# Reordering of the expert phase's normalise, transpose and routing steps, with the semaphore waits around them

A Trainium2 kernel in raw Bass, reviewed for correctness before it was run.

## The reference

~~~python
import numpy as np
import jax
import jax.numpy as jnp
def _softmax(x, axis=-1):
    return jax.nn.softmax(x, axis=axis)
def _gelu(x):
    return jax.nn.gelu(x, approximate=True)
def _silu(x):
    return jax.nn.silu(x)
def _sigmoid(x):
    return jax.nn.sigmoid(x)
def _layernorm(x, axis=-1, eps=1e-05):
    m = jnp.mean(x, axis=axis, keepdims=True)
    v = jnp.var(x, axis=axis, keepdims=True)
    return (x - m) / jnp.sqrt(v + eps)
def _scatter_add(tgt, idx, src, axis=0):
    return tgt.at[idx].add(src)
def _segment_sum(src, seg, n):
    return jax.ops.segment_sum(src, seg, n)
kernel_name = 'mk_seq_preln_d1_jaxref_r4_a92396'
def setup_inputs(seed: int=0):
    np.random.seed(seed)
    _w = jnp.asarray
    def _L0_attn_setup():
        import jax, jax.numpy as jnp
        import numpy as np
        B, N, D = (4, 512, 256)
        H = 16
        HD = D // H
        SCALE = 1.0 / HD
        NEG = -10000.0
        THETA = 10000.0
        def _rope(t):
            d, n = (t.shape[-1], t.shape[-2])
            inv_freq = 1.0 / THETA ** (jnp.arange(0, d, 2, dtype=jnp.float32) / d)
            ang = jnp.arange(n, dtype=jnp.float32)[:, None] * inv_freq[None, :]
            cos = jnp.repeat(jnp.cos(ang), 2, axis=-1)
            sin = jnp.repeat(jnp.sin(ang), 2, axis=-1)
            x1, x2 = (t[..., ::2], t[..., 1::2])
            rot = jnp.stack([-x2, x1], axis=-1).reshape(t.shape)
            return t * cos + rot * sin
        key = jax.random.key(seed)
        ks = jax.random.split(key, 6)
        s = (1.0 / D) ** 0.5
        return {'x': jax.random.normal(ks[0], (B, N, D), jnp.float32), 'Wq': jax.random.normal(ks[1], (D, D), jnp.float32) * s, 'Wk': jax.random.normal(ks[2], (D, D), jnp.float32) * s, 'Wv': jax.random.normal(ks[3], (D, D), jnp.float32) * s, 'Wo': jax.random.normal(ks[4], (D, D), jnp.float32) * s, 'bo': jnp.zeros((D,), jnp.float32)}
    _L0_attn_in = _L0_attn_setup()
    def _L0_ffn_setup():
        import jax, jax.numpy as jnp
        import numpy as np
        D_MODEL = 256
        D_FF = 1024
        N_EXPERTS = 8
        D_EXPERT = D_FF // N_EXPERTS
        TOP_K = 2
        LB_WEIGHT = 0.01
        B, S = (4, 512)
        def _top_k_softmax(logits, k):
            vals, _ = jax.lax.top_k(logits, k)
            thresh = vals[..., -1:]
            masked = jnp.where(logits >= thresh, logits, -jnp.inf)
            return jax.nn.softmax(masked, axis=-1)
        key = jax.random.key(seed)
        ks = jax.random.split(key, 8)
        x = jax.random.normal(ks[0], (B, S, D_MODEL), dtype=jnp.float32)
        w1 = jax.random.normal(ks[1], (N_EXPERTS, D_MODEL, D_EXPERT), dtype=jnp.float32) * (1.0 / np.sqrt(D_MODEL))
        b1 = jnp.zeros((N_EXPERTS, D_EXPERT), dtype=jnp.float32)
        w2 = jax.random.normal(ks[2], (N_EXPERTS, D_EXPERT, D_MODEL), dtype=jnp.float32) * (1.0 / np.sqrt(D_EXPERT))
        b2 = jnp.zeros((N_EXPERTS, D_MODEL), dtype=jnp.float32)
        centroids = jax.random.normal(ks[3], (N_EXPERTS, D_MODEL), dtype=jnp.float32) * 0.02
        w_route = jax.random.normal(ks[4], (N_EXPERTS, D_MODEL), dtype=jnp.float32) * (1.0 / np.sqrt(D_MODEL))
        return {'x': x, 'w1': w1, 'b1': b1, 'w2': w2, 'b2': b2, 'centroids': centroids, 'w_route': w_route}
    _L0_ffn_in = _L0_ffn_setup()
    _d = {'L0_attn_x': _L0_attn_in['x'], 'L0_attn_Wq': _L0_attn_in['Wq'], 'L0_attn_Wk': _L0_attn_in['Wk'], 'L0_attn_Wv': _L0_attn_in['Wv'], 'L0_attn_Wo': _L0_attn_in['Wo'], 'L0_attn_bo': _L0_attn_in['bo'], 'L0_ffn_w1': _L0_ffn_in['w1'], 'L0_ffn_b1': _L0_ffn_in['b1'], 'L0_ffn_w2': _L0_ffn_in['w2'], 'L0_ffn_b2': _L0_ffn_in['b2'], 'L0_ffn_centroids': _L0_ffn_in['centroids'], 'L0_ffn_w_route': _L0_ffn_in['w_route']}
    _x0 = _d['L0_attn_x']
    _d['L0_attn_x'] = jax.random.normal(jax.random.fold_in(jax.random.key(seed), 1), (4, 2048, 256), dtype=_x0.dtype)
    del _x0
    return _d
def reference(L0_attn_x, L0_attn_Wq, L0_attn_Wk, L0_attn_Wv, L0_attn_Wo, L0_attn_bo, L0_ffn_w1, L0_ffn_b1, L0_ffn_w2, L0_ffn_b2, L0_ffn_centroids, L0_ffn_w_route):
    def _L0_attn_ref(x, Wq, Wk, Wv, Wo, bo):
        import jax, jax.numpy as jnp
        import numpy as np
        B, N, D = (4, 512, 256)
        H = 16
        HD = D // H
        SCALE = 1.0 / HD
        NEG = -10000.0
        THETA = 10000.0
        def _rope(t):
            d, n = (t.shape[-1], t.shape[-2])
            inv_freq = 1.0 / THETA ** (jnp.arange(0, d, 2, dtype=jnp.float32) / d)
            ang = jnp.arange(n, dtype=jnp.float32)[:, None] * inv_freq[None, :]
            cos = jnp.repeat(jnp.cos(ang), 2, axis=-1)
            sin = jnp.repeat(jnp.sin(ang), 2, axis=-1)
            x1, x2 = (t[..., ::2], t[..., 1::2])
            rot = jnp.stack([-x2, x1], axis=-1).reshape(t.shape)
            return t * cos + rot * sin
        b, n, _ = x.shape
        q = (x @ Wq.T).reshape(b, n, H, HD).transpose(0, 2, 1, 3)
        k = (x @ Wk.T).reshape(b, n, H, HD).transpose(0, 2, 1, 3)
        v = (x @ Wv.T).reshape(b, n, H, HD).transpose(0, 2, 1, 3)
        q = _rope(q)
        k = _rope(k)
        i = jnp.arange(n)
        add_mask = jnp.where(i[:, None] >= i[None, :], 0.0, NEG).astype(x.dtype)
        scores = jnp.einsum('bhqd,bhkd->bhqk', q, k) * SCALE + add_mask
        attn = jax.nn.softmax(scores, axis=-1)
        out = jnp.einsum('bhqk,bhkd->bhqd', attn, v)
        out = out.transpose(0, 2, 1, 3).reshape(b, n, H * HD)
        return out @ Wo.T + bo
    def _L0_ffn_ref(x, w1, b1, w2, b2, centroids, w_route):
        import jax, jax.numpy as jnp
        import numpy as np
        D_MODEL = 256
        D_FF = 1024
        N_EXPERTS = 8
        D_EXPERT = D_FF // N_EXPERTS
        TOP_K = 2
        LB_WEIGHT = 0.01
        B, S = (4, 512)
        def _top_k_softmax(logits, k):
            vals, _ = jax.lax.top_k(logits, k)
            thresh = vals[..., -1:]
            masked = jnp.where(logits >= thresh, logits, -jnp.inf)
            return jax.nn.softmax(masked, axis=-1)
        eps = 1e-12
        x_norm = x / jnp.maximum(jnp.linalg.norm(x, axis=-1, keepdims=True), eps)
        c_norm = centroids / jnp.maximum(jnp.linalg.norm(centroids, axis=-1, keepdims=True), eps)
        cos_scores = jnp.einsum('bsd,ed->bse', x_norm, c_norm)
        route_scores = jnp.einsum('bsd,ed->bse', x, w_route)
        logits = cos_scores + route_scores
        gates = _top_k_softmax(logits, TOP_K)
        h = jax.nn.gelu(jnp.einsum('bsd,edh->bseh', x, w1) + b1, approximate=False)
        expert_out = jnp.einsum('bseh,ehd->bsed', h, w2) + b2
        out = jnp.einsum('bse,bsed->bsd', gates, expert_out)
        return out
    x = L0_attn_x
    x = x + _L0_attn_ref(_layernorm(x, axis=-1), L0_attn_Wq, L0_attn_Wk, L0_attn_Wv, L0_attn_Wo, L0_attn_bo)
    x = x + _L0_ffn_ref(_layernorm(x, axis=-1), L0_ffn_w1, L0_ffn_b1, L0_ffn_w2, L0_ffn_b2, L0_ffn_centroids, L0_ffn_w_route)
    return x
_drawn_inputs = setup_inputs
def setup_inputs(seed=0):
    import zlib
    import numpy as np
    out = dict(_drawn_inputs(seed))
    spreads = {'L0_attn_bo': (0.0, 0.1), 'L0_ffn_b1': (0.0, 0.1), 'L0_ffn_b2': (0.0, 0.1)}
    factors = {}
    for name, (base, spread) in spreads.items():
        noise = np.random.default_rng([zlib.crc32(name.encode()), seed]).standard_normal(out[name].shape)
        drawn = base * np.exp(spread * noise) if base else spread * noise
        out[name] = jnp.asarray(drawn.astype(out[name].dtype))
    for name, factor in factors.items():
        out[name] = (out[name] * factor).astype(out[name].dtype)
    return out
~~~

## The kernel before

This version passed the check below.

Parts that the change does not touch are left out, as marked.

~~~python
from contextlib import ExitStack
import concourse.bass as bass
from concourse import mybir
F32 = mybir.dt.float32
BF16 = mybir.dt.bfloat16
F32R = mybir.dt.float32r
I32 = mybir.dt.int32
ALU = mybir.AluOpType
ACT = mybir.ActivationFunctionType
AX = mybir.AxisListType
P = 128
B, N, D = 4, 2048, 256
H, HD = 16, 16
E, F = 8, 128
CH = 512
NC = N // CH
NCH = B * NC
TT = CH // P
KD = D // P
JH = 4
NG = H // JH
NKB = N // P
R = 6
QPART = (0, 0, 1, 1, 0, 2)
KPART = (0, 1, 0, 1, 2, 0)
PRODUCTS = ((0, 0), (0, 1), (1, 0))
SCORE_BOUND = 60.0
WEIGHT_BOUND = 1e6
LEAD = 2
def done(n):
    return n + 1 + LEAD
def two_before(n):
# ... lines 33 to 38 left out
def layer_kernel(nc, x, wqkv, wo, bo, w1, b1, w2, b2, lowest, cent, wr, cos, sin, tri, causal, head_mask, ident, out):
    ctx = ExitStack()
    with ctx:
        def sb(name, shape, dt=F32):
            return ctx.enter_context(nc.sbuf_tensor(name, shape, dt))
        def sem(name):
            return ctx.enter_context(nc.semaphore(name))
        parts_dram = nc.dram_tensor("parts_dram", (3, 2, B, D, N), BF16, kind="Internal").ap()
        v_dram = nc.dram_tensor("v_dram", (B, P, NG, NKB, JH * 2 * HD), F32, kind="Internal").ap()
        att_dram = nc.dram_tensor("att_dram", (NCH, D, CH), F32, kind="Internal").ap()
        bank = ctx.enter_context(nc.psum_tensor("bank", [P, 8, CH], F32))
# ... lines 50 to 71 left out
HEADS_WORDS = JH * N + NKB * JH * 2 * HD
# ... lines 73 to 79 left out
LOADS = 2 * R + 1
# ... lines 81 to 88 left out
def project(nc, ctx, x, wqkv, cos, sin, head_mask, ident_sb, bank, parts_dram, v_dram, heads, bounded):
    def sb(name, shape, dt=F32):
        return ctx.enter_context(nc.sbuf_tensor(name, shape, dt))
    def sem(name):
        return ctx.enter_context(nc.semaphore(name))
    NT = 2 * KD
# ... lines 95 to 136 left out
    xnT_high_ready = sem("a_xnT_high_ready")
    xnT_ready = sem("a_xnT_ready")
    w_high_ready = sem("a_w_high_ready")
    w_ready = sem("a_w_ready")
# ... lines 141 to 151 left out
    LN_STEPS, ROPE_STEPS = 2, 2
    def over_chunks(body, meanwhile=None):
        def run(eng):
# ... lines 155 to 157 left out
            for c in range(NC):
                body(eng, B - 1, c, NC - 1 - c)
                if c == 1 and meanwhile:
                    meanwhile(eng)
        return run
    def halves(b, c):
        return b * (NC // 2) + c // 2 + 1
    with nc.Block() as block:
        @block.sync
        def _(sp):
# ... lines 168 to 175 left out
            sp.dma_start(head_sb[:], head_mask).then_inc(head_loaded, 16)
            sp.wait_ge(xn_ready, 1 + LEAD)
            load_x(2, 0)
            def preload(sp):
# ... lines 180 to 183 left out
            def body(sp, b, c, ahead):
                n, u = b * NC + c, c % 2
                if ahead >= 3:
                    wait_alone(sp, xn_ready, done(n) + 1, passed)
                    load_x(n + 3, 1 - u)
                wait_alone(sp, v_ready, done(n), passed)
                for t in range(TT):
                    sp.dma_start(v_dram[bass.ds(b, 1), :, :, c * TT + t, :].rearrange("o p g r -> p (o g) r"),
                                 v_sb[u][:, t].rearrange("p (g j) r -> p g (j r)", g=NG)).then_inc(v_stored[u], 16)
                for q in range(2):
                    wait_alone(sp, part2_ready, done(n) * 2 - 1 + q, passed)
                    for i in range(3):
                        sp.dma_start(parts_dram[i, q, bass.ds(b, 1), :, c * CH:(c + 1) * CH]
# ... lines 197 to 203 left out
        def _(pe):
            def transposes(n, u):
                pe.wait_ge(xn_ready, done(n))
                pe.wait_ge(xnT_ready, done(n) - 1)
                for k in range(KD):
                    for t in range(TT):
# ... lines 210 to 221 left out
            def body(pe, b, c, ahead):
                n, u = b * NC + c, c % 2
                pe.wait_ge(xnT_ready, done(n))
                for t in range(NT):
                    if t % KD == 0:
                        pe.wait_ge(qk_read[t // KD], n + 1)
                    for k in range(KD):
                        for i, (a, z) in enumerate(PRODUCTS):
                            mm = pe.matmul(bank[:, 2 + t, :], w[a][:, k, t * P:(t + 1) * P], xnT[u][z][:, k, :],
                                           start=(k + i == 0), stop=(k == KD - 1 and i == 2))
                    if t % KD == KD - 1:
                        mm.then_inc(qk_summed, 1)
                    if t == KD - 1 and ahead >= 1:
                        transposes(n + 1, 1 - u)
                pe.wait_ge(v_ready, done(n) - 1)
                for t in range(TT):
                    for k in range(KD):
                        for i, (a, z) in enumerate(PRODUCTS):
                            mm = pe.matmul(bank[:, 6 + t // 2, (t % 2) * D:(t % 2 + 1) * D],
                                           xnT[u][a][:, k, t * P:(t + 1) * P], w[z][:, k, 2 * D:3 * D],
                                           start=(k + i == 0), stop=(k == KD - 1 and i == 2))
                mm.then_inc(v_summed, 1)
            over_chunks(body)(pe)
# ... lines 245 to 249 left out
        def _(act):
            act.sem_inc(v_ready, LEAD)
            act.sem_inc(xn_ready, LEAD)
            act.wait_ge(weights_loaded, 48)
            nc.scalar.copy(w[0][:], w_in[:]).then_inc(w_high_ready, 1)
# ... lines 255 to 257 left out
            def normed(n, u):
                act.wait_ge(shift_ready, n + 1)
                act.wait_ge(xnT_summed, two_before(n))
                for t in range(TT):
                    ins = nc.scalar.activation(xn[u][:, t], x_sb[u][:, t], ACT.Identity, bias=shift[:, t],
                                               scale=rstd[:, t])
                ins.then_inc(xn_ready, 1)
            def turned(n, u):
                act.wait_ge(xnT_summed, done(n))
                nc.scalar.copy(xnT[u][0][:], bank[:, 0:KD, :]).then_inc(xnT_high_ready, 1)
            def part(i, n, u, q):
                of = slice(KD * q, KD * (q + 1))
# ... lines 270 to 281 left out
            spread(1)
            turned(0, 0)
            normed(1, 1)
            spread(2)
            turned(1, 1)
            q_parts(0, 0, 1)
            part(1, 0, 0, 0)
            def body(act, b, c, ahead):
# ... lines 290 to 302 left out
                if ahead >= 2:
                    turned(n + 2, u)
                if ahead >= 1:
                    q_parts(n + 1, 1 - u, halves(b, c + 1))
# ... lines 307 to 341 left out
        def _(dve):
            dve.sem_inc(rot_ready[0], 1)
            dve.sem_inc(halves_ready, 1)
            for q in range(2):
                dve.sem_inc(qk_read[q], 1)
            dve.sem_inc(xnT_ready, LEAD)
            def statistics(n, loads, u):
                dve.wait_ge(x_loaded[u], 16 * loads)
# ... lines 350 to 356 left out
            def factors(n):
                dve.wait_ge(std_ready, n + 1)
                dve.wait_ge(xn_ready, done(n) - 1)
                nc.vector.reciprocal(rstd[:], std[:]).then_inc(ln_step, 1)
                dve.wait_ge(ln_step, n * LN_STEPS + 2)
                nc.vector.scalar_tensor_tensor(out=shift[:], in0=mv[:, :, 0:1], scalar=-1.0, in1=rstd[:],
                                               op0=ALU.mult, op1=ALU.mult).then_inc(shift_ready, 1)
            def lows(n, u):
                dve.wait_ge(xnT_high_ready, n + 1)
                nc.vector.tensor_tensor(xnT[u][1][:], bank[:, 0:KD, :], xnT[u][0][:].bitcast(F32),
                                        ALU.subtract).then_inc(xnT_ready, 1)
            def rotate(n, u, c, q):
                def table(of_angles):
# ... lines 370 to 373 left out
                nc.vector.tensor_tensor(cosed[q][:], bank[:, 2 + KD * q:2 + KD * (q + 1), :], table(cos_sb),
                                        ALU.mult).then_inc(qk_read[q], 1)
                dve.wait_ge(rope_step, n * ROPE_STEPS + q + 1)
                ins = nc.vector.tensor_tensor(swapped[q][:], swapped[q][:], table(sin_sb), ALU.mult)
                if q == 1:
                    ins.then_inc(halves_ready, 1)
# ... lines 380 to 392 left out
            nc.vector.tensor_tensor(gram[:], bank[:, 2:2 + NT, 0:P], head_sb[:].unsqueeze(1).to_broadcast([P, NT, P]),
                                    ALU.mult).then_inc(gram_step, 1)
            nc.vector.tensor_reduce(limits[:, 2:3], w_in[:].rearrange("p k n -> p (k n)"), AX.X, ALU.max,
                                    apply_absolute_value=True).then_inc(gram_step, 1)
# ... lines 397 to 417 left out
            dve.wait_ge(gram_step, 5)
            nc.vector.tensor_tensor(within[:, 0:1], largest[:, 0:1], largest[:, 1:2], ALU.mult)
            nc.vector.tensor_scalar(within[:, 1:2], largest[:, 2:3], WEIGHT_BOUND, None, ALU.is_le).then_inc(gram_step, 1)
            dve.wait_ge(gram_step, 6)
            nc.vector.tensor_scalar(largest[:, 0:1], within[:, 0:1], (SCORE_BOUND * HD / D) ** 2, None, ALU.is_le)\
              .then_inc(gram_step, 1)
            dve.wait_ge(gram_step, 7)
            nc.vector.tensor_tensor(bounded[:], largest[:, 0:1], within[:, 1:2], ALU.mult).then_inc(gram_step, 1)
            dve.wait_ge(gram_step, 8)
class ExpertWeights:
# ... lines 428 to 465 left out
    def prepare(self, nc, dve):
        dve.wait_ge(self.cent_loaded, 16)
        nc.vector.tensor_tensor(self.cent_sq[:], self.cent_sb[:], self.cent_sb[:], ALU.mult).then_inc(self.cent_step, 1)
        dve.wait_ge(self.cent_step, 1)
        nc.vector.tensor_reduce(self.cent_n[:], self.cent_sq[:], AX.X, ALU.add).then_inc(self.cent_step, 1)
# ... lines 471 to 479 left out
        nc.vector.scalar_tensor_tensor(out=self.b2_sb[:], in0=self.b2_high[:].bitcast(F32), scalar=self.lowest_sb[:, 0:1], in1=self.b2_in[:],
                                       op0=ALU.mult, op1=ALU.add).then_inc(self.low_ready, 1)
        dve.wait_ge(self.cent_rooted, 1)
        nc.vector.tensor_scalar(self.cent_s[:], self.cent_s[:], 1e-12, None, ALU.max).then_inc(self.cent_rooted, 1)
        dve.wait_ge(self.cent_rooted, 2)
        nc.vector.reciprocal(self.cent_n[:], self.cent_s[:]).then_inc(self.cent_step, 1)
        dve.wait_ge(self.cent_step, 3)
        nc.vector.tensor_scalar(self.cent_sb[:], self.cent_sb[:], self.cent_n[:, 0:1], None, ALU.mult).then_inc(self.cent_step, 1)
    def root(self, nc, pool):
        nc.gpsimd.memset(self.cent_half[:], 0.5).then_inc(self.half_set, 1)
        pool.wait_ge(self.half_set, 1)
        pool.wait_ge(self.cent_step, 2)
        nc.gpsimd.tensor_tensor(self.cent_s[:], self.cent_n[:], self.cent_half[:], ALU.pow).then_inc(self.cent_rooted, 1)
def attend(nc, ctx, tri, bounded, bank, parts_dram, v_dram, att_dram, heads, weights, weight_sources):
    def sb(name, shape, dt=F32):
        return ctx.enter_context(nc.sbuf_tensor(name, shape, dt))
    def sem(name):
        return ctx.enter_context(nc.semaphore(name))
# ... lines 498 to 500 left out
    PB = 8
# ... lines 502 to 517 left out
    GS = len(steps)
    body_steps = [(u, c, kb) for u in range(2) for c, kb in steps]
    SB = len(body_steps)
    on_diagonal = [kb >= c * TT for _, c, kb in body_steps]
    MB = 2 * sum(on_diagonal)
# ... lines 523 to 527 left out
    with nc.Block() as block:
        @block.sync
        def _(sp):
            weights.load(sp, tri_sb, tri, tri_loaded, *weight_sources)
            with where(sp, bounded, 1):
                def stores(b, g):
                    for c in range(NC):
                        k = c % 2
                        wait_alone(sp, o_ready, done(b * NG * NC + g * NC + c), passed)
                        for j in range(JH):
                            row = (g * JH + j) * HD
# ... lines 539 to 608 left out
        def _(pool):
            weights.root(nc, pool)
            with where(pool, bounded, 1):
                pool.wait_ge(tri_loaded, 16)
                with pool.Fori(0, B * NG // 2) as i:
                    for m in range(2 * SB):
                        u, c, kb = body_steps[m // 2]
                        if on_diagonal[m // 2]:
                            off = first_column(c, kb)
                            pool.wait_ge(probs_ready, i * 2 * SB + m + 1)
                            nc.gpsimd.tensor_tensor(probs[m % PB][:, :, off:off + P], probs[m % PB][:, :, off:off + P],
                                                    tri_sb[:], ALU.mult).then_inc(probs_masked, 1)
        @block.vector
        def _(dve):
# ... lines 623 to 625 left out
            with where(dve, bounded, 1):
                with dve.Fori(0, B * NG // 2) as i:
                    for n in range(SB):
# ... lines 629 to 633 left out
                        nc.vector.tensor_copy(o_sb[k][:], bank[:, 6 + k, :]).then_inc(o_copied, 1)
                        wait_alone(dve, o_copied, done(i * 2 * NC + q), passed)
                        nc.vector.stream_shuffle(sums[:], o_sb[k][:], [HD + r % HD for r in range(2 * HD)])\
                          .then_inc(norm_step, 1)
# ... lines 638 to 640 left out
                        dve.wait_ge(o_stored[k], 16 * JH * (i * NC + q // 2 + 1))
                        nc.vector.tensor_tensor(o_norm[k][:], o_sb[k][:], sums[:], ALU.mult).then_inc(o_ready, 1)
def attend_unbounded(nc, ctx, causal, bounded, ident_sb, bank, parts_dram, v_dram, att_dram):
    def sb(name, shape, dt=F32):
        return ctx.enter_context(nc.sbuf_tensor(name, shape, dt))
    def sem(name):
        return ctx.enter_context(nc.semaphore(name))
# ... lines 648 to 675 left out
    LOADS = 2 * R + 1
    GT = JH * NKB
# ... lines 678 to 688 left out
    with nc.Block() as block:
# ... lines 690 to 742 left out
        def _(dve):
            with where(dve, bounded, 0):
                dve.wait_ge(causal_loaded, 16)
                def tile(b, g, j, c, s, n):
                    wait_alone(dve, scores_summed, n + 1, passed)
                    nc.vector.scalar_tensor_tensor(
                        out=scores[:].rearrange("p (k t) -> p k t", k=NC), in0=bank[:, 0:NC, :], scalar=1.0 / HD,
                        in1=causal_sb[:, bass.ds(N - P - s * P - c * CH, N)].rearrange("p (k t) -> p k t", k=NC),
                        op0=ALU.mult, op1=ALU.add).then_inc(scores_masked, 1)
                    dve.wait_ge(scores_masked, n + 1)
                    nc.vector.tensor_reduce(top[:], scores[:], AX.X, ALU.max).then_inc(top_found, 1)
                    dve.wait_ge(top_found, n + 1)
                    nc.vector.tensor_scalar(minus_top[:], top[:], -1.0, None, ALU.mult).then_inc(top_negated, 1)
                    dve.wait_ge(o_summed, n + 1)
                    nc.vector.tensor_copy(o_sb[:], bank[0:2 * HD, 4, 0:P]).then_inc(o_copied, 1)
# ... lines 758 to 763 left out
                    dve.wait_ge(o_stored, 16 * (n + 1))
                    nc.vector.tensor_tensor(o_norm[:], o_sb[:], sums[:], ALU.mult).then_inc(o_ready, 1)
                over_tiles(dve, none, tile)
def experts(nc, ctx, x, weights, shared, ident_sb, bank, att_dram, out):
    def sb(name, shape, dt=F32):
        return ctx.enter_context(nc.sbuf_tensor(name, shape, dt))
    def sem(name):
        return ctx.enter_context(nc.semaphore(name))
# ... lines 772 to 790 left out
    var_eps = sb("c_var_eps", [P, TT])
    rstd = sb("c_rstd", [P, TT])
    sq = sb("c_sq", [P, TT])
    root = sb("c_root", [P, TT])
    length = [sb(f"c_length{u}", [P, TT]) for u in range(2)]
    scored = sb("c_scored", [P, TT, 2 * E])
    logits = sb("c_logits", [P, TT, E])
# ... lines 798 to 802 left out
    gates = [sb(f"c_gates{u}", [P, TT, E]) for u in range(2)]
    gate_halves = sb("c_gate_halves", [P, TT, 3 * E], F32R)
    gatesT = sb("c_gatesT", [3 * E, CH], F32R)
    HB = 4
    hid32 = [sb(f"c_hid32{i}", [P, CH]) for i in range(HB)]
    hid = [sb(f"c_hid{i}", [P, E, CH], F32R) for i in range(2)]
    acc = [from_shared(4 + u) for u in range(2)]
    y = [from_shared(6 + u) for u in range(2)]
    passed = sem("c_passed")
    att_loaded = [sem(f"c_att_loaded{u}") for u in range(2)]
    out_stored = [sem(f"c_out_stored{u}") for u in range(2)]
    consts_set = sem("c_consts_set")
    routeT_summed = sem("c_routeT_summed")
    route_ready = sem("c_route_ready")
    o_summed = sem("c_o_summed")
    x_added = sem("c_x_added")
    x2_ready = sem("c_x2_ready")
    ln_step = sem("c_ln_step")
    var_ready = sem("c_var_ready")
    rstd_ready = sem("c_rstd_ready")
    xn_ready = sem("c_xn_ready")
    xnT_summed = sem("c_xnT_summed")
    xnT_high_ready = sem("c_xnT_high_ready")
    xnT_ready = sem("c_xnT_ready")
    att_high = sem("c_att_high")
    att_ready = sem("c_att_ready")
    scoresT_summed = sem("c_scoresT_summed")
    scoresT_ready = sem("c_scoresT_ready")
    hid32_ready = sem("c_hid32_ready")
    hid_high = sem("c_hid_high")
    scores_summed = sem("c_scores_summed")
    gate_step = sem("c_gate_step")
    exps_ready = sem("c_exps_ready")
    gates_ready = sem("c_gates_ready")
    gates_high = sem("c_gates_high")
    gate_halves_ready = sem("c_gate_halves_ready")
    gatesT_summed = sem("c_gatesT_summed")
    gatesT_ready = sem("c_gatesT_ready")
    hid_summed = sem("c_hid_summed")
    hid_ready = sem("c_hid_ready")
    y_summed = sem("c_y_summed")
    y_added = sem("c_y_added")
    Y_BANKS = (3, 6, 7)
    YB = (E + 1) * TT // 2
    EARLY, LATE = range(TT // 2), range(TT // 2, TT)
    LN_STEPS = 2
    GATE_STAGES = 10
    with nc.Block() as block:
# ... lines 851 to 859 left out
        def _(sp):
# ... lines 861 to 870 left out
            def body(sp, i, u, n, ahead):
                if ahead >= 3:
                    sp.wait_ge(att_ready, n + 2)
                    wait_alone(sp, x_added, n + 2, passed)
                    load(n + 3, 1 - u)
                wait_alone(sp, y_added, done(n) * YB, passed)
                sp.dma_start(out[bass.ds(n * CH, CH), :].rearrange("(t p) d -> p t d", p=P), y[u][:])\
                  .then_inc(out_stored[u], 16)
            over_chunks(body, apart=2)(sp)
            for u in range(2):
                sp.wait_ge(out_stored[u], 16 * (NCH // 2 + 1))
        @block.tensor
        def _(pe):
            def projected(n, u, tiles):
                pe.wait_ge(att_ready, n + 1)
                for t in tiles:
                    for k in range(KD):
                        for i, (a, z) in enumerate(PRODUCTS):
                            mm = pe.matmul(bank[:, 4 + t // 2, (t % 2) * D:(t % 2 + 1) * D],
                                           att[u][a][:, k, t * P:(t + 1) * P], wo_sb[z][:, k, :],
                                           start=(k + i == 0), stop=(k == KD - 1 and i == 2))
                mm.then_inc(o_summed, 1)
            def turned(n, u):
                pe.wait_ge(xn_ready, done(n))
                pe.wait_ge(xnT_ready, done(n) - 1)
                for k in range(KD):
                    for t in range(TT):
                        mm = pe.transpose(bank[:, 4 + k, t * P:(t + 1) * P], xn[u][:, t, k * P:(k + 1) * P], ident_sb[:])
                mm.then_inc(xnT_summed, 1)
            def routed(n, u):
                pe.wait_ge(xnT_ready, done(n))
                for k in range(KD):
                    for t in range(TT):
                        mm = pe.matmul(bank[32 * t:32 * (t + 1), 2, 0:P], route[:, k, :],
                                       xnT32[u][:, k, t * P:(t + 1) * P], start=(k == 0), stop=(k == KD - 1))
                mm.then_inc(scoresT_summed, 1)
            def scored_back(n):
                pe.wait_ge(scoresT_ready, n + 1)
                pe.transpose(bank[:, 2, P:2 * P], scoresT[:], ident_sb[:]).then_inc(scores_summed, 1)
            def first_product(n, u, e):
                pe.wait_ge(xnT_ready, done(n))
                pe.wait_ge(hid32_ready, n * E + e - 1 + LEAD * E)
                for k in range(KD):
                    for i, (a, z) in enumerate(PRODUCTS):
                        mm = pe.matmul(bank[:, e % 2, :], w1_sb[a][:, k, e, :], xnT[u][z][:, k, :],
                                       start=(k + i == 0), stop=(k == KD - 1 and i == 2))
                mm.then_inc(hid_summed, 1)
            def second_product(n, e):
                pe.wait_ge(hid_ready, n * E + e + 1)
                for t in range(TT):
                    m = e * TT // 2 + t // 2
                    if t % 2 == 0:
# ... lines 923 to 943 left out
                        mm.then_inc(y_summed, 1)
            pe.sem_inc(xnT_summed, LEAD)
            for k in range(KD):
                pe.transpose(bank[:, 2, k * 2 * E:k * 2 * E + E], cent_sb[:, k * P:(k + 1) * P], ident_sb[0:E, 0:E])
                mm = pe.transpose(bank[:, 2, k * 2 * E + E:(k + 1) * 2 * E], wr_sb[:, k * P:(k + 1) * P], ident_sb[0:E, 0:E])
            mm.then_inc(routeT_summed, 1)
            for tiles in (EARLY, LATE):
                projected(0, 0, tiles)
            pe.wait_ge(route_ready, 2)
            turned(0, 0)
            for e in range(E):
                first_product(0, 0, e)
                if e == 1:
                    for tiles in (EARLY, LATE):
                        projected(1, 1, tiles)
            turned(1, 1)
            routed(0, 0)
            scored_back(0)
            def body(pe, i, u, n, ahead):
                for e in range(E):
                    second_product(n, e)
                    if e == E - 1 and ahead >= 2:
                        turned(n + 2, u)
                    if ahead >= 1:
                        first_product(n + 1, 1 - u, e)
                    if e == 0:
                        turned_gates(n)
                    if e == 1 and ahead >= 1:
                        pe.wait_ge(gatesT_ready, n + 1)
                        routed(n + 1, 1 - u)
                    if e == 2 and ahead >= 1:
                        scored_back(n + 1)
                    if e in (2, 3) and ahead >= 2:
                        projected(n + 2, u, (EARLY, LATE)[e - 2])
                last_bias(n)
            over_chunks(body)(pe)
        @block.scalar
        def _(act):
            act.sem_inc(hid32_ready, LEAD * E)
            def att_highs(n, i, u):
                act.wait_ge(att_loaded[u], 32 * (i + 1))
                act.wait_ge(o_summed, 2 * (n - 1)) if not isinstance(n, int) or n >= 2 else None
                nc.scalar.copy(att[u][0][:], att_sb[u][:]).then_inc(att_high, 1)
            def turned(n, u):
                act.wait_ge(xnT_summed, done(n))
                nc.scalar.copy(xnT[u][0][:], bank[:, 4:4 + KD, :]).then_inc(xnT_high_ready, 1)
                nc.scalar.copy(xnT32[u][:], bank[:, 4:4 + KD, :]).then_inc(xnT_high_ready, 1)
            def scores_out(n):
                act.wait_ge(scoresT_summed, n + 1)
                nc.scalar.copy(scoresT[:], bank[:, 2, 0:P]).then_inc(scoresT_ready, 1)
            def exped(n):
                act.wait_ge(gate_step, n * GATE_STAGES + 6)
                nc.scalar.activation(exps[:], shifted[:], ACT.Exp).then_inc(exps_ready, 1)
            def hidden(n, e):
                act.wait_ge(hid_summed, n * E + e + 1)
                if not isinstance(n, int) or n * E + e >= HB:
                    act.wait_ge(hid_ready, n * E + e + 1 - HB)
                nc.scalar.activation(hid32[e % HB][:], bank[:, e % 2, :], ACT.Gelu, bias=b1_sb[:, e:e + 1])\
                  .then_inc(hid32_ready, 1)
                act.wait_ge(hid32_ready, n * E + e + 1 + LEAD * E)
                nc.scalar.copy(hid[0][:, e, :], hid32[e % HB][:]).then_inc(hid_high, 1)
            att_highs(0, 0, 0)
            att_highs(1, 0, 1)
            turned(0, 0)
            for e in range(E):
                hidden(0, e)
            turned(1, 1)
            scores_out(0)
            exped(0)
            def body(act, i, u, n, ahead):
                for e in range(E):
                    if e == E - 1 and ahead >= 2:
                        turned(n + 2, u)
                    if ahead >= 1:
                        hidden(n + 1, e)
                    if e == 0:
                        act.wait_ge(gatesT_summed, n + 1)
                        nc.scalar.copy(gatesT[:], bank[0:3 * E, 2, :]).then_inc(gatesT_ready, 1)
                        if ahead >= 2:
                            att_highs(n + 2, i + 1, u)
                    if e == 1 and ahead >= 1:
                        scores_out(n + 1)
                    if e == 5 and ahead >= 1:
                        exped(n + 1)
            over_chunks(body)(act)
        @block.gpsimd
        def _(pool):
            nc.gpsimd.memset(minus_half[:], -0.5).then_inc(consts_set, 1)
            nc.gpsimd.memset(half[:], 0.5).then_inc(consts_set, 1)
            pool.wait_ge(consts_set, 2)
            def roots(n):
                pool.wait_ge(var_ready, n + 1)
                nc.gpsimd.tensor_tensor(rstd[:], var_eps[:], minus_half[:], ALU.pow).then_inc(rstd_ready, 1)
                nc.gpsimd.tensor_tensor(root[:], sq[:], half[:], ALU.pow).then_inc(rstd_ready, 1)
            def att_lows(n, u):
                pool.wait_ge(att_high, n + 1)
                nc.gpsimd.tensor_tensor(att[u][1][:], att_sb[u][:], att[u][0][:].bitcast(F32),
                                        ALU.subtract).then_inc(att_ready, 1)
            def x_and_bias(n, i, u):
                pool.wait_ge(att_loaded[u], 32 * (i + 1))
                if not isinstance(n, int) or n >= 2:
                    pool.wait_ge(y_added, (n - 2) * YB + 2 + LEAD * YB)
                nc.gpsimd.tensor_tensor(x2[u][:], x_sb[u][:], bo_sb[:], ALU.add).then_inc(x_added, 1)
            def low(n, e):
                pool.wait_ge(hid_high, n * E + e + 1)
                nc.gpsimd.tensor_tensor(hid[1][:, e, :], hid32[e % HB][:], hid[0][:, e, :].bitcast(F32),
# ... lines 1050 to 1059 left out
            def body(pool, i, u, n, ahead):
                for e in range(E):
                    if e == 5 and ahead >= 2:
                        roots(n + 2)
                    if ahead >= 1:
                        low(n + 1, e)
                    if e == 0 and ahead >= 2:
                        att_lows(n + 2, u)
                    if e == 2 and ahead >= 2:
                        x_and_bias(n + 2, i + 1, u)
            over_chunks(body)(pool)
        @block.vector
        def _(dve):
            dve.sem_inc(xn_ready, LEAD)
            dve.sem_inc(xnT_ready, LEAD)
            nc.vector.memset(route[:], 0.0).then_inc(route_ready, 1)
            dve.sem_inc(y_added, LEAD * YB)
            for u in range(2):
                dve.sem_inc(out_stored[u], 16)
            dve.wait_ge(routeT_summed, 1)
            dve.wait_ge(route_ready, 1)
            nc.vector.tensor_copy(route[:, :, 0:2 * E], bank[:, 2, 0:KD * 2 * E].rearrange("p (k e) -> p k e", k=KD))\
              .then_inc(route_ready, 1)
            def lows(n, u):
                dve.wait_ge(xnT_high_ready, 2 * (n + 1))
                nc.vector.tensor_tensor(xnT[u][1][:], bank[:, 4:4 + KD, :], xnT[u][0][:].bitcast(F32),
                                        ALU.subtract).then_inc(xnT_ready, 1)
            def norm(n, u, stage):
                if stage == 0:
                    dve.wait_ge(x_added, n + 1)
                    dve.wait_ge(o_summed, 2 * (n + 1))
                    nc.vector.tensor_tensor(x2[u][:], bank[:, 4:6, :].rearrange("p a (b d) -> p (a b) d", b=2), x2[u][:],
                                            ALU.add).then_inc(x2_ready, 1)
                if stage in (1, 2):
                    dve.wait_ge(x2_ready, n + 1)
                    for t in (EARLY, LATE)[stage - 1]:
                        ins = nc.vector.bn_stats(stats[:, t], x2[u][:, t])
                    if stage == 2:
                        ins.then_inc(ln_step, 1)
                if stage == 3:
                    wait_alone(dve, ln_step, n * LN_STEPS + 1, passed)
                    for t in range(TT):
                        ins = nc.vector.bn_aggr(mv[:, t], stats[:, t])
                    ins.then_inc(ln_step, 1)
                    dve.wait_ge(ln_step, n * LN_STEPS + 2)
                    nc.vector.tensor_scalar(sq[:], mv[:, :, 1], float(D), None, ALU.mult)
                    nc.vector.tensor_scalar(var_eps[:], mv[:, :, 1], 1e-5, None, ALU.add).then_inc(var_ready, 1)
                if stage == 4:
                    dve.wait_ge(rstd_ready, 2 * (n + 1))
                    dve.wait_ge(xnT_summed, two_before(n))
                    nc.vector.tensor_tensor(length[u][:], root[:], rstd[:], ALU.mult)
                if stage in (4, 5):
                    for t in (EARLY, LATE)[stage - 4]:
                        ins = nc.vector.tensor_scalar(xn[u][:, t], x2[u][:, t], mv[:, t, 0:1], rstd[:, t:t + 1],
                                                      ALU.subtract, ALU.mult)
                if stage == 5:
                    ins.then_inc(xn_ready, 1)
            def gate(n, u, stage):
                def link(ins):
                    ins.then_inc(gate_step, 1)
                if stage > GATE_STAGES:
                    pass
                elif stage == 4:
                    wait_alone(dve, gate_step, n * GATE_STAGES + stage, passed)
                elif stage > 0:
                    dve.wait_ge(gate_step, n * GATE_STAGES + stage)
                if stage == 0:
                    dve.wait_ge(xn_ready, done(n))
                    link(nc.vector.tensor_scalar(length[u][:], length[u][:], 1e-12, None, ALU.max))
                if stage == 1:
                    link(nc.vector.reciprocal(length[u][:], length[u][:]))
                if stage == 2:
                    dve.wait_ge(scores_summed, n + 1)
                    link(nc.vector.tensor_copy(scored[:], bank[:, 2, P:2 * P].rearrange("p (t e) -> p t e", t=TT)[:, :, 0:2 * E]))
                if stage == 3:
                    for t in range(TT):
                        ins = nc.vector.scalar_tensor_tensor(out=logits[:, t], in0=scored[:, t, 0:E],
                                                             scalar=length[u][:, t:t + 1],
                                                             in1=scored[:, t, E:2 * E], op0=ALU.mult, op1=ALU.add)
                    link(ins)
                if stage == 4:
                    for t in range(TT):
                        ins = nc.vector.max(top[:, t], logits[:, t])
                    link(ins)
                if stage == 5:
                    link(nc.vector.tensor_tensor(shifted[:], logits[:], top[:, :, 0:1].to_broadcast([P, TT, E]),
                                                 ALU.subtract))
                if stage == 6:
                    link(nc.vector.tensor_tensor(kept[:], logits[:], top[:, :, 1:2].to_broadcast([P, TT, E]), ALU.is_ge))
                if stage == 7:
                    dve.wait_ge(exps_ready, n + 1)
                    link(nc.vector.tensor_tensor(kept[:], kept[:], exps[:], ALU.mult))
                if stage == 8:
                    link(nc.vector.tensor_reduce(total[:], kept[:], AX.X, ALU.add))
                if stage == 9:
                    link(nc.vector.reciprocal(total[:], total[:]))
                if stage == 10:
                    nc.vector.tensor_tensor(gates[u][:], kept[:], total[:].unsqueeze(2).to_broadcast([P, TT, E]),
                                            ALU.mult).then_inc(gates_ready, 1)
                if stage == 11:
                    dve.wait_ge(gates_ready, n + 1)
# ... lines 1161 to 1168 left out
            def add(n, i, u, m):
# ... lines 1170 to 1173 left out
                if e < E:
                    for t in (2 * a, 2 * a + 1):
                        ins = nc.vector.scalar_tensor_tensor(
                            out=acc[u][:, t], in0=bank[:, Y_BANKS[m % 3], (t % 2) * D:(t % 2 + 1) * D],
                            scalar=gates[u][:, t, e:e + 1], in1=(x2 if e == 0 else acc)[u][:, t],
                            op0=ALU.mult, op1=ALU.add)
                else:
                    if a == 0:
# ... lines 1182 to 1196 left out
            def body(dve, i, u, n, ahead):
                dve.wait_ge(gates_ready, n + 1)
                for m in range(YB):
                    add(n, i, u, m)
                    if ahead >= 1 and m in gate_at:
                        gate(n + 1, 1 - u, gate_at.index(m))
                    if ahead >= 2 and m in norm_at:
                        norm(n + 2, u, norm_at.index(m))
                if ahead >= 2:
                    lows(n + 2, u)
            over_chunks(body)(dve)
def kernel(**inputs):
# ... lines 1209 to 1232 left out
    aps = {k: nc.dram_tensor(k, a.shape, mybir.dt.from_np(a.dtype), kind="ExternalInput").ap() for k, a in arrays.items()}
    out = nc.dram_tensor("out", (B * N, D), F32, kind="ExternalOutput").ap()
# ... lines 1235 to 1238 left out
~~~

## The change

The change shortens the chain from the second layer norm to the expert products. The vector engine starts `xn` as soon as `rstd` exists and computes `length` afterwards under its own semaphore, `length_ready`. `lows` starts after the first scalar copy of the transposed tile, and the router matmuls wait for the second copy directly. The transposes for chunk n+2 and their evacuation move behind the last expert of the loop body, so that they do not hold up `first_product` and `hidden`.

~~~diff
--- before.py
+++ after.py
@@ -820,8 +820,9 @@
     ln_step = sem("c_ln_step")
     var_ready = sem("c_var_ready")
     rstd_ready = sem("c_rstd_ready")
     xn_ready = sem("c_xn_ready")
+    length_ready = sem("c_length_ready")
     xnT_summed = sem("c_xnT_summed")
     xnT_high_ready = sem("c_xnT_high_ready")
     xnT_ready = sem("c_xnT_ready")
     att_high = sem("c_att_high")
@@ -897,9 +898,9 @@
                     for t in range(TT):
                         mm = pe.transpose(bank[:, 4 + k, t * P:(t + 1) * P], xn[u][:, t, k * P:(k + 1) * P], ident_sb[:])
                 mm.then_inc(xnT_summed, 1)
             def routed(n, u):
-                pe.wait_ge(xnT_ready, done(n))
+                pe.wait_ge(xnT_high_ready, 2 * (n + 1))
                 for k in range(KD):
                     for t in range(TT):
                         mm = pe.matmul(bank[32 * t:32 * (t + 1), 2, 0:P], route[:, k, :],
                                        xnT32[u][:, k, t * P:(t + 1) * P], start=(k == 0), stop=(k == KD - 1))
@@ -961,10 +962,8 @@
             scored_back(0)
             def body(pe, i, u, n, ahead):
                 for e in range(E):
                     second_product(n, e)
-                    if e == E - 1 and ahead >= 2:
-                        turned(n + 2, u)
                     if ahead >= 1:
                         first_product(n + 1, 1 - u, e)
                     if e == 0:
                         turned_gates(n)
@@ -974,8 +973,10 @@
                     if e == 2 and ahead >= 1:
                         scored_back(n + 1)
                     if e in (2, 3) and ahead >= 2:
                         projected(n + 2, u, (EARLY, LATE)[e - 2])
+                if ahead >= 2:
+                    turned(n + 2, u)
                 last_bias(n)
             over_chunks(body)(pe)
         @block.scalar
         def _(act):
@@ -1011,10 +1012,8 @@
             scores_out(0)
             exped(0)
             def body(act, i, u, n, ahead):
                 for e in range(E):
-                    if e == E - 1 and ahead >= 2:
-                        turned(n + 2, u)
                     if ahead >= 1:
                         hidden(n + 1, e)
                     if e == 0:
                         act.wait_ge(gatesT_summed, n + 1)
@@ -1024,8 +1023,10 @@
                     if e == 1 and ahead >= 1:
                         scores_out(n + 1)
                     if e == 5 and ahead >= 1:
                         exped(n + 1)
+                if ahead >= 2:
+                    turned(n + 2, u)
             over_chunks(body)(act)
         @block.gpsimd
         def _(pool):
             nc.gpsimd.memset(minus_half[:], -0.5).then_inc(consts_set, 1)
@@ -1080,9 +1081,9 @@
             dve.wait_ge(route_ready, 1)
             nc.vector.tensor_copy(route[:, :, 0:2 * E], bank[:, 2, 0:KD * 2 * E].rearrange("p (k e) -> p k e", k=KD))\
               .then_inc(route_ready, 1)
             def lows(n, u):
-                dve.wait_ge(xnT_high_ready, 2 * (n + 1))
+                dve.wait_ge(xnT_high_ready, 2 * n + 1)
                 nc.vector.tensor_tensor(xnT[u][1][:], bank[:, 4:4 + KD, :], xnT[u][0][:].bitcast(F32),
                                         ALU.subtract).then_inc(xnT_ready, 1)
             def norm(n, u, stage):
                 if stage == 0:
@@ -1104,17 +1105,18 @@
                     dve.wait_ge(ln_step, n * LN_STEPS + 2)
                     nc.vector.tensor_scalar(sq[:], mv[:, :, 1], float(D), None, ALU.mult)
                     nc.vector.tensor_scalar(var_eps[:], mv[:, :, 1], 1e-5, None, ALU.add).then_inc(var_ready, 1)
                 if stage == 4:
-                    dve.wait_ge(rstd_ready, 2 * (n + 1))
+                    dve.wait_ge(rstd_ready, 2 * n + 1)
                     dve.wait_ge(xnT_summed, two_before(n))
-                    nc.vector.tensor_tensor(length[u][:], root[:], rstd[:], ALU.mult)
                 if stage in (4, 5):
                     for t in (EARLY, LATE)[stage - 4]:
                         ins = nc.vector.tensor_scalar(xn[u][:, t], x2[u][:, t], mv[:, t, 0:1], rstd[:, t:t + 1],
                                                       ALU.subtract, ALU.mult)
                 if stage == 5:
                     ins.then_inc(xn_ready, 1)
+                    dve.wait_ge(rstd_ready, 2 * (n + 1))
+                    nc.vector.tensor_tensor(length[u][:], root[:], rstd[:], ALU.mult).then_inc(length_ready, 1)
             def gate(n, u, stage):
                 def link(ins):
                     ins.then_inc(gate_step, 1)
                 if stage > GATE_STAGES:
@@ -1123,9 +1125,9 @@
                     wait_alone(dve, gate_step, n * GATE_STAGES + stage, passed)
                 elif stage > 0:
                     dve.wait_ge(gate_step, n * GATE_STAGES + stage)
                 if stage == 0:
-                    dve.wait_ge(xn_ready, done(n))
+                    dve.wait_ge(length_ready, n + 1)
                     link(nc.vector.tensor_scalar(length[u][:], length[u][:], 1e-12, None, ALU.max))
                 if stage == 1:
                     link(nc.vector.reciprocal(length[u][:], length[u][:]))
                 if stage == 2:
~~~

## The check

The check is the build for the chip, then a run in the instruction-level simulator with its race detector on. The run must end, and the outputs must be finite and agree with the reference within bounds. The ways it can end:

A. it passes
B. a data race: two accesses to the same memory (SBUF, PSUM or DRAM) that nothing orders, a PSUM bank conflict among them
C. a semaphore race: a wait that different increments can meet, or an increment or clear that is not ordered with a wait and can change what the wait sees
D. deadlock or hang: instructions wait on each other for ever, whether the build finds the cycle, the simulator stops, or the run times out
E. NaN or inf turns up in an output or on the way
F. wrong values: finite, but they differ from the reference by more than the check allows
G. a read of memory that was never written or still holds another tile's data, or an access out of bounds
H. the build refuses the kernel: no space, an operand or instruction that the hardware rules do not allow, or a check of the builder such as low-precision accumulation
I. the chip stops the program with an error

## The review, before the run

**PSUM banks 4 and 5 (most risk).** Four parties use these banks.
- PE `projected` writes `bank[:, 4 + t // 2, ...]`.
- PE `turned` writes `bank[:, 4 + k, ...]`.
- ACT `turned` reads `bank[:, 4:4 + KD, :]` twice, first into `xnT[u][0]` and then into `xnT32[u]`. Each copy increments `xnT_high_ready`.
- DVE reads the banks in `lows` and in `norm` stage 0.

Before the change, `lows(n)` waited for `2 * (n + 1)`, so both ACT copies were finished. `xnT_ready` at `done(n)` therefore told PE that ACT and DVE had both left the banks. Now `lows` waits for `2 * n + 1`. `xnT_ready` covers only the first ACT copy and says nothing about the second.

Loop body: PE runs `routed(n + 1)` at e == 1, and its new wait `xnT_high_ready, 2 * (n + 1)` covers the second copy of chunk n+1. `projected(n + 2)` at e 2 and 3 and `turned(n + 2)` at the end come later. These are ordered.

Prologue: the order differs. PE runs `turned(0, 0)`, `first_product(0, 0, 0)`, `first_product(0, 0, 1)`, then `projected(1, 1, tiles)` at e == 1. `routed(0, 0)` comes only after `turned(1, 1)`. The waits before `projected(1, 1)` are:
- `xnT_ready >= done(0) = 3`. This is met by `lows(0)`, which needs only `xnT_high_ready >= 1`.
- `hid32_ready >= 15` and then `>= 16`. Both are met by `act.sem_inc(hid32_ready, LEAD * E)`, which is 16 at the start. The first wait that needs `hidden(0, 0)` is 17, at e == 2, after `projected(1, 1)`.
- `att_ready >= 2`. Pool's `att_lows(1)` needs `att_high >= 2`, and ACT issues both `att_highs` before its `turned(0, 0)`.

No shown wait puts ACT's `xnT32[0]` copy before PE's first write to bank 4. With ordinary latencies the copy ends well before two expert products finish, but timing is not an order. A Pool prologue that ran `low(0, 0)` before `att_lows(1)` would close this. Those lines are hidden, and that order is unlikely.

**Same banks, two readers.** After the first copy, DVE `lows` and ACT's second copy read banks 4 and 5 on all partitions with nothing between them, for every chunk. The Trainium skill's PSUM page says that ScalarE and VectorE reads of one bank and quadrant at the same time collide, even read against read. The old wait kept them apart.

**`xnT32`.** `routed` waits for both copies of its own chunk. Safe.

**`rstd` and `root`.** Pool increments `rstd_ready` for `rstd` first and `root` second. Waiting for `2 * n + 1` before `xn` and `2 * (n + 1)` before `length` matches. The next `roots` waits for `var_ready`, which DVE raises later in program order than the `length` read. Safe.

**`length`.** There is one increment per `norm`, and `gate(n)` waits for n+1. The buffers alternate by `u`. The earlier reads by `gate` are on the same engine, behind `gate_step` waits. Safe.

**Deadlock.** PE's `turned(n + 2)` needs `xn_ready` from `norm` stage 5. It was already ahead of `last_bias`, so stage 5 cannot depend on the bias sums. `hidden(n + 1, 7)` needs `first_product(n + 1, 7)`, which PE now issues before the transposes. ACT's `turned` follows, and `lows` comes last on DVE. No cycle.

**Semaphore counts.** `xnT_high_ready` is incremented only by ACT, twice per chunk and in order. Both its waiters use values it reaches. `length_ready` has one producer.

**`xnT[u]` reuse.** ACT writes after `xnT_summed`, which PE raises after the previous readers in program order. Safe.

**Numerics and shapes.** The arithmetic, dtypes and shapes are unchanged. No new read of unwritten memory.

**Least trusted place.** The relaxed wait in `lows`, together with the prologue's `projected(1, 1, tiles)` ahead of `routed(0, 0)`.

Chances: A 15%, B 77%, C 2%, D 2%, E 0.5%, F 1.5%, G 0.5%, H 0.5%, I 1%.

Forecast: B.

## The result

The version failed with a data race.

~~~text
PsumBankConflict: PSUM bank conflict (core 0): DVE READ(bank) and the earlier Activation READ(bank) both use PSUM bank 4, partitions 0-31, and nothing orders them: the earlier instruction is Activation instruction #1477 and engine DVE is only synchronized with Activation instructions through #1476. Two engines may not access one 2048-byte PSUM bank within the same 32-partition quadrant at the same time, reads included and whether or not their bytes overlap (here partitions 0-127 on Activation and 0-127 on DVE): the bank is one single-ported RAM per partition and the hardware does not arbitrate. On trn2 the NEFF runs to completion and NRT reports TRAINIUM_NC_ERROR_TYPE_PSUM_COLLISION (NRT_EXEC_COMPLETED_WITH_ERR, code 1004), a colliding read can return corrupted data and a colliding Activation or DVE write is mostly dropped; measured for every pairing of a PE write, an Activation read or write and a DVE read or write in one block, clean across quadrants and across banks. Order the two with a semaphore wait, or put them on different banks. (neuron-cc's scheduler fences such pairs, in a pass concourse does not run; Tile serializes the accesses to each PSUM bank.)
Prior Instruction I-8560 : ACT TensorCopy out=[dt.float32@c_xnT320_set:[[1024, 128], [1, 1024]]] in=[dt.float32@bank_set+2048:[[4096, 128], [1, 1024]]]  update:S[c_xnT_high_ready]++1
Current Instruction I-9073 : DVE TensorTensor wait:S[c_xnT_high_ready]>=1 out=[dt.float32r@c_xnT01_set:[[1024, 128], [1, 1024]]] in=[dt.float32@bank_set+2048:[[4096, 128], [1, 1024]], dt.float32@c_xnT00_set:[[1024, 128], [1, 1024]]] op=AluOpType.subtract  update:S[c_xnT_ready]++1
  Fil
~~~

## The repair

A later version passed the same check. Against the failing version:

~~~diff
--- before.py
+++ after.py
@@ -893,19 +893,19 @@
                 mm.then_inc(o_summed, 1)
             def turned(n, u):
                 pe.wait_ge(xn_ready, done(n))
                 pe.wait_ge(xnT_ready, done(n) - 1)
                 for k in range(KD):
                     for t in range(TT):
                         mm = pe.transpose(bank[:, 4 + k, t * P:(t + 1) * P], xn[u][:, t, k * P:(k + 1) * P], ident_sb[:])
                 mm.then_inc(xnT_summed, 1)
             def routed(n, u):
-                pe.wait_ge(xnT_high_ready, 2 * (n + 1))
+                pe.wait_ge(xnT_ready, done(n))
                 for k in range(KD):
                     for t in range(TT):
                         mm = pe.matmul(bank[32 * t:32 * (t + 1), 2, 0:P], route[:, k, :],
                                        xnT32[u][:, k, t * P:(t + 1) * P], start=(k == 0), stop=(k == KD - 1))
                 mm.then_inc(scoresT_summed, 1)
             def scored_back(n):
                 pe.wait_ge(scoresT_ready, n + 1)
                 pe.transpose(bank[:, 2, P:2 * P], scoresT[:], ident_sb[:]).then_inc(scores_summed, 1)
             def first_product(n, u, e):
@@ -1076,19 +1076,19 @@
             nc.vector.memset(route[:], 0.0).then_inc(route_ready, 1)
             dve.sem_inc(y_added, LEAD * YB)
             for u in range(2):
                 dve.sem_inc(out_stored[u], 16)
             dve.wait_ge(routeT_summed, 1)
             dve.wait_ge(route_ready, 1)
             nc.vector.tensor_copy(route[:, :, 0:2 * E], bank[:, 2, 0:KD * 2 * E].rearrange("p (k e) -> p k e", k=KD))\
               .then_inc(route_ready, 1)
             def lows(n, u):
-                dve.wait_ge(xnT_high_ready, 2 * n + 1)
+                dve.wait_ge(xnT_high_ready, 2 * (n + 1))
                 nc.vector.tensor_tensor(xnT[u][1][:], bank[:, 4:4 + KD, :], xnT[u][0][:].bitcast(F32),
                                         ALU.subtract).then_inc(xnT_ready, 1)
             def norm(n, u, stage):
                 if stage == 0:
                     dve.wait_ge(x_added, n + 1)
                     dve.wait_ge(o_summed, 2 * (n + 1))
                     nc.vector.tensor_tensor(x2[u][:], bank[:, 4:6, :].rearrange("p a (b d) -> p (a b) d", b=2), x2[u][:],
                                             ALU.add).then_inc(x2_ready, 1)
                 if stage in (1, 2):
~~~

## Which parts matter

Each of these was run through the same check:

- only the part of the repair at lines 902 to 902 (from `pe.wait_ge(xnT_high_ready, 2 * (n + 1))`) of the failing version: failed with a data race, as before
- only the part of the repair at lines 1085 to 1085 (from `dve.wait_ge(xnT_high_ready, 2 * n + 1)`) of the failing version: passed the check

## Why

**The fault.** The failing line is in the vector engine's `lows`: `dve.wait_ge(xnT_high_ready, 2 * n + 1)`. Before the change it read `2 * (n + 1)`.

ACT's `turned(n, u)` makes two copies out of the same two banks. The first is `nc.scalar.copy(xnT[u][0][:], bank[:, 4:4 + KD, :])` and the second is `nc.scalar.copy(xnT32[u][:], bank[:, 4:4 + KD, :])`. Each adds 1 to `xnT_high_ready`. After chunk n's first copy the count is 2n + 1, and after the second it is 2n + 2.

The new wait covers the data that `lows` needs. `lows` reads the bank and `xnT[u][0]`, and the first copy has finished writing `xnT[u][0]`. It does not read `xnT32`. But `lows` also reads `bank[:, 4:4 + KD, :]`, the very banks that the second copy is still reading. Neither instruction writes the banks, and no data depends on the order. The hazard lies in the banks alone.

**How the message comes about.** The tool prints `wait:S[c_xnT_high_ready]>=1`. With 2n + 1 = 1 this is n = 0. The destinations agree: `c_xnT01` is `xnT[0][1]` and `c_xnT320` is `xnT32[0]`.

1. ACT's first copy of chunk 0 raises the count to 1.
2. ACT goes straight on to the second copy, instruction #1477, which will raise the count to 2.
3. DVE's wait for 1 is met at step 1, so its subtract may start during step 2.

That is why DVE is synchronised only "through #1476". The bank operand starts at offset 2048 with 1024 elements per partition. At 512 fp32 per bank that is banks 4 and 5 on all 128 partitions, so every quadrant overlaps.

**The repair.** The line that matters is the one in `lows`, put back to `2 * (n + 1)`. On its own it passed the check. It is a cure: the DVE read now starts only after both ACT reads have completed. The price is that the second copy and the subtract no longer overlap.

The line in `routed`, put back to `pe.wait_ge(xnT_ready, done(n))`, has nothing to do with this failure. On its own it failed as before. With `lows` restored, either wait in `routed` is enough. The direct wait counts both copies of the chunk, and the old wait goes through `lows`, which now waits for both copies.

The rest of the change stays in the repaired version and passed with it: `length_ready`, the split of the `rstd_ready` waits, and the move of both `turned` calls behind the expert loop.

**What is not settled.** The review also described PE's `projected(1, 1, tiles)` writing banks 4 and 5 in the prologue, with no shown wait on the second copy of chunk 0. The tool printed a different pair, so no run shows whether that order was really missing; the Pool prologue is left out. Restoring the wait in `lows` closes that path as well. `first_product(0, 0, 0)` waits for `xnT_ready` to reach done(0) = 3, which is LEAD = 2 plus one from `lows(0)`, and that increment now implies both copies. `lows` has the same wait for every later chunk, but only chunk 0 was reported.

## On a chip

It would do harm on a chip whenever the two reads are in one bank at the same time, which is likely because ACT's second copy directly follows the first. The Trainium skill's page "PSUM — Partial Sum Buffer" reports ScalarE-read with VectorE-read on one bank and quadrant as a measured collision: the run ends with status 1004 and colliding reads mostly return wrong data, here values bound for `xnT32` or `xnT[u][1]`. No chip run of this kernel is shown.

## The review in hindsight

The forecast B was right, and the review named the pair that the tool reported. The deciding step was: "After the first copy, DVE `lows` and ACT's second copy read banks 4 and 5 on all partitions with nothing between them, for every chunk." It counted two increments per chunk against a wait for the first one. It then applied the rule that two reads of a bank also collide, instead of stopping at the satisfied data dependency.

The one flaw is of weight. The longest passage goes to PE's `projected(1, 1, tiles)` in the prologue, which depends on lines left out and which the tool did not report. The two-reader conflict needs only the shown `turned` and `lows`, so it deserved first place.

Of the points closed as safe, `length_ready`, the `rstd_ready` split and the moved `turned` calls stayed in the version that passed.

## What to carry to other kernels

When a wait is lowered so that a consumer starts earlier, list everything that the old count had kept apart, not only the data that the consumer reads. In PSUM, two engines that only read the same bank and quadrant still need an order between them. Where one producer increments a semaphore several times per trip, write down which instruction each value stands for, and ask which later instruction of that producer still touches the same banks.
